# Interleaving the input transposes and weight splits with the first attention layer's projection groups, and regrouping the hand-over between the two attention layers

A Trainium2 kernel in raw Bass, reviewed for correctness before it was run.

## The reference

~~~python
import numpy as np
import jax
import jax.numpy as jnp
def _softmax(x, axis=-1):
    return jax.nn.softmax(x, axis=axis)
def _gelu(x):
    return jax.nn.gelu(x, approximate=True)
def _silu(x):
    return jax.nn.silu(x)
def _sigmoid(x):
    return jax.nn.sigmoid(x)
def _layernorm(x, axis=-1, eps=1e-05):
    m = jnp.mean(x, axis=axis, keepdims=True)
    v = jnp.var(x, axis=axis, keepdims=True)
    return (x - m) / jnp.sqrt(v + eps)
def _scatter_add(tgt, idx, src, axis=0):
    return tgt.at[idx].add(src)
def _segment_sum(src, seg, n):
    return jax.ops.segment_sum(src, seg, n)
kernel_name = 'mk_adj_resnorm_d4_adj_r2_622e81'
def setup_inputs(seed: int=0):
    np.random.seed(seed)
    _w = jnp.asarray
    def _rec_inputs():
        import jax
        import jax.numpy as jnp
        _gk = jax.random.key(seed)
        x = -0.0002928 + 1 * jax.random.normal(jax.random.fold_in(_gk, 1), (2048, 256), jnp.float32)
        _a = jax.random.bernoulli(jax.random.fold_in(_gk, 2), 0.000976562, (2048, 2048))
        _af = _a.astype(jnp.float32)
        adj = _af
        return (x, adj)
    x, adj = _rec_inputs()
    def _L0_gnn_setup():
        import jax, jax.numpy as jnp
        import numpy as np
        N = 4096
        D = 256
        L = 2
        NEG_SLOPE = 0.01
        def _gat_layer(x, W, adj):
            proj = x @ W
            Wh, Ws = jnp.split(proj, 2, axis=-1)
            scores = Wh @ Ws.T
            a = jax.nn.softmax(scores, axis=-1) * adj
            out = a @ Wh
            out = out + x
            return jax.nn.leaky_relu(out, NEG_SLOPE)
        key = jax.random.key(seed)
        k1, k2, k3 = jax.random.split(key, 3)
        inputs = jax.random.normal(k1, (N, D), dtype=jnp.float32)
        adj = jax.random.randint(k2, (N, N), 0, 2).astype(jnp.float32)
        W_stack = jax.random.normal(k3, (L, D, 2 * D), dtype=jnp.float32) * (1.0 / np.sqrt(D))
        return {'inputs': inputs, 'adj': adj, 'W_stack': W_stack}
    _L0_gnn_all = _L0_gnn_setup()
    _L0_gnn_in = {k: v for k, v in _L0_gnn_all.items() if k in ('W_stack',)}
    del _L0_gnn_all
    def _L1_gnn_setup():
        import jax, jax.numpy as jnp
        import numpy as np
        N = 4096
        DIN = 256
        DOUT = 256
        key = jax.random.key(seed)
        k1, k2, k3 = jax.random.split(key, 3)
        H_in = jax.random.normal(k1, (N, DIN), dtype=jnp.float32)
        u = jax.random.uniform(k2, (N, N), dtype=jnp.float32)
        upper = (u < 0.005).astype(jnp.float32)
        upper = jnp.triu(upper, k=1)
        A = upper + upper.T
        limit = np.sqrt(6.0 / (DIN + DOUT)).astype(np.float32)
        W = jax.random.uniform(k3, (DIN, DOUT), dtype=jnp.float32, minval=-limit, maxval=limit)
        return {'H_in': H_in, 'A': A, 'W': W}
    _L1_gnn_all = _L1_gnn_setup()
    _L1_gnn_in = {k: v for k, v in _L1_gnn_all.items() if k in ('W',)}
    del _L1_gnn_all
    def _L2_gnn_setup():
        import jax, jax.numpy as jnp
        import numpy as np
        N = 8192
        F_IN = 256
        F_OUT = 256
        key = jax.random.key(seed)
        k = jax.random.split(key, 6)
        h = jax.random.normal(k[0], (N, F_IN), dtype=jnp.float32)
        adj = jax.random.uniform(k[1], (N, N), dtype=jnp.float32)
        W_neigh = jax.random.normal(k[2], (F_OUT, F_IN), dtype=jnp.float32) * (1.0 / np.sqrt(F_IN))
        b_neigh = jax.random.normal(k[3], (F_OUT,), dtype=jnp.float32) * 0.01
        W_self = jax.random.normal(k[4], (F_OUT, F_IN), dtype=jnp.float32) * (1.0 / np.sqrt(F_IN))
        b_self = jax.random.normal(k[5], (F_OUT,), dtype=jnp.float32) * 0.01
        return {'h': h, 'adj': adj, 'W_neigh': W_neigh, 'b_neigh': b_neigh, 'W_self': W_self, 'b_self': b_self}
    _L2_gnn_all = _L2_gnn_setup()
    _L2_gnn_in = {k: v for k, v in _L2_gnn_all.items() if k in ('W_neigh', 'b_neigh', 'W_self', 'b_self')}
    del _L2_gnn_all
    def _L3_gnn_setup():
        import jax, jax.numpy as jnp
        import numpy as np
        N, NFEAT, NHID = (5000, 256, 128)
        key = jax.random.key(seed)
        k_x, k_adj, k_w1, k_b1, k_w2, k_b2 = jax.random.split(key, 6)
        x = jax.random.normal(k_x, (N, NFEAT), dtype=jnp.float32)
        adj = jax.random.uniform(k_adj, (N, N), dtype=jnp.float32)
        s1 = 1.0 / np.sqrt(NHID)
        s2 = 1.0 / np.sqrt(NFEAT)
        W1 = jax.random.uniform(k_w1, (NFEAT, NHID), minval=-s1, maxval=s1, dtype=jnp.float32)
        b1 = jax.random.uniform(k_b1, (NHID,), minval=-s1, maxval=s1, dtype=jnp.float32)
        W2 = jax.random.uniform(k_w2, (NHID, NFEAT), minval=-s2, maxval=s2, dtype=jnp.float32)
        b2 = jax.random.uniform(k_b2, (NFEAT,), minval=-s2, maxval=s2, dtype=jnp.float32)
        return {'x': x, 'adj': adj, 'W1': W1, 'b1': b1, 'W2': W2, 'b2': b2}
    _L3_gnn_all = _L3_gnn_setup()
    _L3_gnn_in = {k: v for k, v in _L3_gnn_all.items() if k in ('W1', 'b1', 'W2', 'b2')}
    del _L3_gnn_all
    return {'x': x, 'adj': adj, 'L0_gnn_W_stack': _L0_gnn_in['W_stack'], 'L1_gnn_W': _L1_gnn_in['W'], 'L2_gnn_W_neigh': _L2_gnn_in['W_neigh'], 'L2_gnn_b_neigh': _L2_gnn_in['b_neigh'], 'L2_gnn_W_self': _L2_gnn_in['W_self'], 'L2_gnn_b_self': _L2_gnn_in['b_self'], 'L3_gnn_W1': _L3_gnn_in['W1'], 'L3_gnn_b1': _L3_gnn_in['b1'], 'L3_gnn_W2': _L3_gnn_in['W2'], 'L3_gnn_b2': _L3_gnn_in['b2']}
def reference(x, adj, L0_gnn_W_stack, L1_gnn_W, L2_gnn_W_neigh, L2_gnn_b_neigh, L2_gnn_W_self, L2_gnn_b_self, L3_gnn_W1, L3_gnn_b1, L3_gnn_W2, L3_gnn_b2):
    import jax
    import jax.numpy as jnp
    def _L0_gnn_ref(inputs, adj, W_stack):
        import jax, jax.numpy as jnp
        import numpy as np
        N = 4096
        D = 256
        L = 2
        NEG_SLOPE = 0.01
        def _gat_layer(x, W, adj):
            proj = x @ W
            Wh, Ws = jnp.split(proj, 2, axis=-1)
            scores = Wh @ Ws.T
            a = jax.nn.softmax(scores, axis=-1) * adj
            out = a @ Wh
            out = out + x
            return jax.nn.leaky_relu(out, NEG_SLOPE)
        x = inputs
        for l in range(W_stack.shape[0]):
            x = _gat_layer(x, W_stack[l], adj)
        return x
    def _L1_gnn_ref(H_in, A, W):
        import jax, jax.numpy as jnp
        import numpy as np
        N = 4096
        DIN = 256
        DOUT = 256
        A_ = A + jnp.eye(A.shape[0], dtype=A.dtype)
        d_inv_sqrt = jax.lax.rsqrt(A_.sum(axis=1))
        A_norm = A_ * d_inv_sqrt[:, None] * d_inv_sqrt[None, :]
        H_out = jnp.matmul(jnp.matmul(A_norm, H_in), W)
        return jax.nn.relu(H_out)
    def _L2_gnn_ref(h, adj, W_neigh, b_neigh, W_self, b_self):
        import jax, jax.numpy as jnp
        import numpy as np
        N = 8192
        F_IN = 256
        F_OUT = 256
        deg = jnp.sum(adj, axis=1, keepdims=True) + 1e-05
        adj_norm = adj / deg
        h_neigh = adj_norm @ h
        out = h_neigh @ W_neigh.T + b_neigh + h @ W_self.T + b_self
        return jax.nn.relu(out)
    def _L3_gnn_ref(x, adj, W1, b1, W2, b2):
        import jax, jax.numpy as jnp
        import numpy as np
        N, NFEAT, NHID = (5000, 256, 128)
        h = jax.nn.relu(adj @ (x @ W1) + b1)
        out = adj @ (h @ W2) + b2
        return out
    x = _layernorm(x + _L0_gnn_ref(x, adj, L0_gnn_W_stack), axis=-1)
    x = _layernorm(x + _L1_gnn_ref(x, adj, L1_gnn_W), axis=-1)
    x = _layernorm(x + _L2_gnn_ref(x, adj, L2_gnn_W_neigh, L2_gnn_b_neigh, L2_gnn_W_self, L2_gnn_b_self), axis=-1)
    x = _layernorm(x + _L3_gnn_ref(x, adj, L3_gnn_W1, L3_gnn_b1, L3_gnn_W2, L3_gnn_b2), axis=-1)
    return x
_drawn_inputs = setup_inputs
def setup_inputs(seed=0):
    import zlib
    import numpy as np
    out = dict(_drawn_inputs(seed))
    spreads = {}
    factors = {'L0_gnn_W_stack': 4.859, 'L2_gnn_b_neigh': 8.0, 'L2_gnn_b_self': 8.0}
    for name, (base, spread) in spreads.items():
        noise = np.random.default_rng([zlib.crc32(name.encode()), seed]).standard_normal(out[name].shape)
        drawn = base * np.exp(spread * noise) if base else spread * noise
        out[name] = jnp.asarray(drawn.astype(out[name].dtype))
    for name, factor in factors.items():
        out[name] = (out[name] * factor).astype(out[name].dtype)
    return out
~~~

## The kernel before

This version passed the check below.

Parts that the change does not touch are left out, as marked.

~~~python
from contextlib import ExitStack
import concourse.bass as bass
from concourse import mybir
F32 = mybir.dt.float32
F32R = mybir.dt.float32r
I32 = mybir.dt.int32
ALU = mybir.AluOpType
ACT = mybir.ActivationFunctionType
AX = mybir.AxisListType
P = 128
LO_BITS = 0xFFF
LN_EPS = 1e-5
DEG_EPS = 1e-5
SLOPE = 0.01
def before(b, u, n=1):
    for _ in range(n):
        b, u = (b, 0) if u else (b - 2, 1)
    return b, u
def after(b, u):
    return (b + 2, 0) if u else (b, 1)
class Signal:
    def __init__(self, sem, base):
# ... lines 23 to 32 left out
def adjacency_resnet(nc, x, adj, w_gat, w_gcn, w_neigh, b_neigh, w_self, b_self, w1, b1, w2, b2, out):
    N, D = x.shape
    NT = N // P
    KT = D // P
    CH = 512
    NCH = N // CH
    TPC = CH // P
    LAYERS = w_gat.shape[0]
    AHEAD = NT // NCH
    PIECES = [(q * TPC, (q + 1) * TPC) for q in range(NCH - 1)] + [(NT - TPC, NT - 2), (NT - 2, NT)]
    HID = w1.shape[1]
# ... lines 44 to 47 left out
    xs_dram = nc.dram_tensor("features_scratch", (N, D), F32, kind="Internal").ap()
    rs_dram = nc.dram_tensor("self_term_scratch", (N, D), F32, kind="Internal").ap()
# ... lines 50 to 52 left out
    with ctx:
        def sem(name):
            return ctx.enter_context(nc.semaphore(name))
        def sb(name, shape, dt=F32, scope=ctx):
            return scope.enter_context(nc.sbuf_tensor(name, shape, dt))
# ... lines 58 to 131 left out
        scores = ctx.enter_context(nc.psum_tensor("scores", [P, N], F32))
        tb = [ctx.enter_context(nc.psum_tensor(f"tb{i}", [P, CH], F32)) for i in range(2)]
        ob0 = ctx.enter_context(nc.psum_tensor("ob0", [P, CH], F32))
        xb0 = ctx.enter_context(nc.psum_tensor("xb0", [P, CH], F32))
# ... lines 136 to 204 left out
        G = [Gat(l) for l in range(LAYERS)]
# ... lines 206 to 257 left out
        C = Agg("block1", D, (w2h, w2l, KT, 2 * D), True, False, False)
        Dg = Agg("block2", D, (w3ah, w3al, KT, HID), True, True, False)
        E = Agg("block3a", HID, (w3bh, w3bl, 1, D), False, False, False)
        F = Agg("block3b", D, None, True, False, True)
# ... lines 262 to 274 left out
        def _(sp):
            per_k = "(k p) n -> p k n"
            for g in range(NCH):
                sp.dma_start(keep[:, g * TPC:(g + 1) * TPC, :], x_all[:, g * TPC:(g + 1) * TPC, :]).then_inc(s_x[g], 16)
                if g == 0:
                    sp.dma_start(wg_raw, w_gat[0].rearrange(per_k, p=P)).then_inc(s_wgraw[0], 16)
            sp.dma_start(wn_raw, w_neigh.rearrange(per_k, p=P)).then_inc(s_wraw, 16)
            sp.dma_start(ws_raw, w_self.rearrange(per_k, p=P)).then_inc(s_wraw, 16)
            sp.dma_start(w1_raw, w_gcn.rearrange(per_k, p=P)).then_inc(s_wraw, 16)
            sp.dma_start(w3a_raw, w1.rearrange(per_k, p=P)).then_inc(s_wraw, 16)
            sp.dma_start(w3b_raw, w2).then_inc(s_wraw, 16)
            sp.dma_start(bsum[:, :], b_neigh[None, :].to_broadcast([P, D])).then_inc(s_bias, 16)
            sp.dma_start(bs_raw, b_self[None, :].to_broadcast([P, D])).then_inc(s_bias, 16)
            for l, g in enumerate(G):
# ... lines 289 to 303 left out
                if l == 0:
                    sp.wait_ge(s_wl, 3)
                    sp.wait_ge(s_w2t, 2)
                    sp.wait_ge(s_bsum, 1)
                else:
# ... lines 309 to 316 left out
            def load_nat(t, c):
                ge(sp, C.tr, 4 * t + c - 3)
                sp.dma_start(nat[c], adj_rows[t][:, c * CH:(c + 1) * CH]).then_inc(C.nat[c].sem, 16)
            def store0(t, c):
                sp.wait_ge(n_new, t + 1)
# ... lines 322 to 390 left out
        def _(pool):
            nc.gpsimd.memset(ident[:, :], 0.0).then_inc(s_id, 1)
            pool.wait_ge(s_id, 1)
            nc.gpsimd.affine_select(out=ident[:, :], in_=ident[:, :], compare_op=ALU.not_equal, fill=1.0, base=0,
# ... lines 395 to 399 left out
            for l, g in enumerate(G):
# ... lines 401 to 419 left out
                def residual(b, u):
                    t = b + u
                    ge(pool, g.z, t + 1)
                    alone(pool, passed["gpsimd"])
                    nc.gpsimd.tensor_tensor(zb[u][:, :], zb[u][:, :], keep[:, t, :], ALU.add).then_inc(g.zx.sem, 1)
                def keep_rows(b, u):
                    if l < LAYERS - 1:
                        ge(pool, g.new, b + u + 1)
                        alone(pool, passed["gpsimd"])
                        nc.gpsimd.tensor_copy(keep[:, b + u, :], xs[u][:, :]).then_inc(g.rows.sem, 1)
                def slot(b, u, main=True, nxt=True, av=True, fin=True):
                    if fin:
                        keep_rows(*before(b, u, 2))
# ... lines 433 to 439 left out
                query(0, 0)
                slot(0, 0, av=False, fin=False)
                ge(pool, g.kept, NCH + 1)
                slot(0, 1, fin=False)
                with pool.Fori(1, NT // 2 - 1) as half:
                    b = 2 * half
                    slot(b, 0)
# ... lines 447 to 449 left out
                slot(NT, 0, main=False, nxt=False)
                slot(NT, 1, main=False, nxt=False, av=False)
            def term(a, b, u):
                t = b + u
                ge(pool, a.r, t + 1)
                if a is Dg:
                    ge(pool, a.rin[u], 8 * b + 16)
                    nc.gpsimd.tensor_tensor(zb[u][:, :], zb[u][:, :], rin[u][:, :], ALU.add).then_inc(a.rb.sem, 1)
                elif a is E:
                    nc.gpsimd.tensor_tensor(zb[u][:, 0:HID], zb[u][:, 0:HID], bhid[:, :], ALU.add).then_inc(a.rb.sem, 1)
                else:
                    nc.gpsimd.tensor_tensor(zb[u][:, :], zb[u][:, :], bout[:, :], ALU.add).then_inc(a.rb.sem, 1)
            pool.wait_ge(s_bt, 32)
            for a in (Dg, E, F):
                with pool.Fori(0, NT // 2) as half:
                    b = 2 * half
                    term(a, b, 0)
                    term(a, b, 1)
        @block.scalar
        def _(act):
            def copy(dst, src, **kw):
                return nc.scalar.activation(dst, src, ACT.Copy, **kw)
            act.wait_ge(s_wgraw[0], 16)
            copy(wg_h[:, :, :], wg_raw).then_inc(s_wgh[0], 1)
            for g in range(NCH):
                for k in range(KT):
                    act.wait_ge(s_x0t, KT * g + k + 1)
                    copy(xtall_h[:, k, g * CH:(g + 1) * CH], tb[k][:, :]).then_inc(s_x0h, 1)
            act.wait_ge(s_wraw, 5 * 16)
            copy(w1h[:, :, :], w1_raw).then_inc(s_wh, 1)
            copy(w3ah[:, :, :], w3a_raw).then_inc(s_wh, 1)
            copy(w3bh[:, :], w3b_raw).then_inc(s_wh, 1)
            for k in range(KT):
                act.wait_ge(s_w2t, k + 1)
                copy(w2h[:, k, :], tb[k][:, :]).then_inc(s_w2h, 1)
            def layer(l, g, previous):
                def weight_hi(n):
                    act.wait_ge(s_wgraw[n], 16)
                    ge(act, g.prod, 4 * NCH + 1)
                    copy(wg_h[:, :, :], wg_raw).then_inc(s_wgh[n], 1)
                act.sem_inc(g.kept.sem, 1)
                def group(i):
                    ge(act, g.kept, i + 1)
                    for o in range(KT):
                        ge(act, g.prod, 4 * i + o + 2)
                        copy(wht_g[:, o, :], scores[:, o * CH:(o + 1) * CH]).then_inc(g.staged.sem, 1)
                    for o in range(KT):
                        ge(act, g.prod, 4 * i + KT + o + 2)
                        if not isinstance(i, int):
                            alone(act, passed["scalar"])
                        copy(wst_h[:, o, bass.ts(i, CH)], scores[:, (KT + o) * CH:(KT + o + 1) * CH])\
                            .then_inc(g.wsh.sem, 1)
                    for h in range(2):
                        if l and h == 0:
                            ge(act, G[l - 1].av, 4 * (NT - 1) + i + 1)
                            if not isinstance(i, int):
                                alone(act, passed["scalar"])
                        ge(act, g.vt, 2 * i + h + 1)
                        if not isinstance(i, int):
                            alone(act, passed["scalar"])
                        copy(val[:, bass.ds(i * TPC + 2 * h, 2), 0:D],
                             tb[h][:, :].rearrange("p (a d) -> p a d", a=2)).then_inc(g.vh.sem, 1)
                group(0)
                if l:
                    previous[0](NT, 1, main=False, av=False)
                with act.Fori(1, NCH) as i:
                    group(i)
                def hi(b, u, c):
                    n = 4 * (b + u) + c
                    ge(act, g.tr, n + 1)
                    ge(act, g.av, n - 3)
                    copy(ringh[c], tb[c % 2][:, :]).then_inc(g.ah.sem, 1)
                def exp(b, u, c):
                    t = b + u
                    if c == 0:
                        ge(act, g.nmax, t + 1)
                        ge(act, g.tr, 4 * t - 4)
                        ge(act, g.rsum, t - 1)
                    cs = slice(c * CH, (c + 1) * CH)
                    nc.scalar.activation(prob[u][:, cs], scores[:, cs], ACT.Exp, bias=nmax[u][:, :],
                                         accum_out=rs[u][:, c:c + 1]).then_inc(g.ex.sem, 1)
                def lo_half(b, u):
                    t = b + u
                    ge(act, g.av, 4 * t + 4)
                    ge(act, g.rinv, t + 1)
                    ge(act, g.z, t)
                    copy(tmp[:, :], ob0[:, D:2 * D], scale=rinv[u][:, :]).then_inc(g.tmp.sem, 1)
                def rows_hi(b, u):
                    if l < LAYERS - 1:
                        t = b + u
                        ge(act, g.xtr, t + 1)
                        alone(act, passed["scalar"])
                        copy(xtall_h[:, :, bass.ts(t, P)],
                             xb0[:, 0:D].rearrange("p (k i) -> p k i", k=KT)).then_inc(g.xth.sem, 1)
                def slot(b, u, main=True, av=True, fin=True):
                    p = before(b, u)
                    if av:
                        hi(*p, 0)
                        hi(*p, 1)
# ... lines 549 to 587 left out
            def n_hi(t, u):
                act.wait_ge(n_xtr, t + 1)
                ge(act, n_prj, t - 1)
                copy(xt_h[u][:, :, :], xb[u][:, 0:D].rearrange("p (k i) -> p k i", k=KT)).then_inc(n_xth, 1)
            def n_moving(t, u):
                act.wait_ge(n_prj, t + 1)
                if not isinstance(t, int):
                    alone(act, passed["scalar"])
                copy(pm[:, t, 0:D], jb[u][:, 0:D], scale=dinv[:, bass.ds(t, 1)]).then_inc(n_ph, 1)
            def keep_adj(t, c):
                ge(act, C.tr, 4 * t + c + 1)
                if not isinstance(t, int):
                    alone(act, passed["scalar"])
                copy(adjt[:, t, c * CH:(c + 1) * CH], tb[c % 2][:, :]).then_inc(C.kept.sem, 1)
            hi(NT - 2, 1, 0)
            hi(NT - 2, 1, 1)
# ... lines 604 to 631 left out
            def parts(k, a):
                w, prev = a.w, aggs[k - 1] if k else None
                def split(q):
                    js = slice(*PIECES[q])
                    ge(act, prev.mm, 4 * (NT - 1) + min(q + 1, NCH))
                    ge(act, prev.pk, js.stop)
                    copy(pm[:, js, 0:w], keep[:, js, 0:w]).then_inc(a.ph.sem, 1)
                def rows_hi(b, u):
                    t = b + u
# ... lines 641 to 646 left out
                def lo_half(b, u):
# ... lines 648 to 654 left out
                    elif a is Dg:
                        kw = {"scale": rdeg[:, bass.ds(t, 1)]}
                    copy(tmp[:, 0:w], ob[u][:, w:2 * w], **kw).then_inc(a.tmp.sem, 1)
                def deviation(b, u):
                    t = b + u
# ... lines 660 to 663 left out
                def keep_proj(b, u):
                    t = b + u
                    if a.proj:
                        width = min(D, a.proj[3])
                        ge(act, a.prj, t + 1)
                        alone(act, passed["scalar"])
                        copy(keep[:, t, 0:width], jb[u][:, 0:width]).then_inc(a.pk.sem, 1)
                return split, rows_hi, lo_half, deviation, keep_proj
            def general():
                for k, a in enumerate(aggs):
                    split, rows_hi, lo_half, deviation, keep_proj = parts(k, a)
                    def hi(t, c):
# ... lines 676 to 679 left out
                        alone(act, passed["scalar"])
                        copy(ringh[c], adjt[:, t, c * CH:(c + 1) * CH]).then_inc(a.ah.sem, 1)
                    def slot(b, u, main=True, nxt=True, ep=True, fin=True, fresh=True):
                        t = b + u
# ... lines 684 to 723 left out
            def exact():
                def front(k, b, u):
# ... lines 726 to 731 left out
                    alone(act, passed["scalar"])
                    copy(stat[u][:, 0:N // 2], adjt[:, t, 0:N // 2]).then_inc(a.front.sem, 1)
                for k, a in enumerate(aggs):
                    _, rows_hi, lo_half, deviation, keep_proj = parts(k, a)
# ... lines 736 to 795 left out
                    front(k + 1, 2, 0)
                    keep_proj(NT - 2, 1)
                    split(4)
            act.wait_ge(s_flag, 1)
            low = act.value_load(anylow[0:1, 0:1])
            with act.If(low > 0):
                general()
            with act.Else():
                exact()
        @block.vector
        def _(dve):
            dve.wait_ge(s_id, 2)
            nc.vector.tensor_copy(identr[:, :], ident[:, :]).then_inc(s_idr, 1)
            def rest(dst, v, h):
                return nc.vector.tensor_tensor(dst, v, h.bitcast(F32), ALU.subtract)
            dve.wait_ge(s_wgh[0], 1)
            rest(wg_l[:, :, :], wg_raw, wg_h[:, :, :]).then_inc(s_wgl[0], 1)
            for g in range(NCH):
                for k in range(KT):
                    dve.wait_ge(s_x0h, KT * g + k + 1)
                    gs = slice(g * CH, (g + 1) * CH)
                    rest(xtall_l[:, k, gs], tb[k][:, :], xtall_h[:, k, gs]).then_inc(s_x0l, 1)
            dve.wait_ge(s_wh, 3)
            rest(w1l[:, :, :], w1_raw, w1h[:, :, :]).then_inc(s_wl, 1)
            rest(w3al[:, :, :], w3a_raw, w3ah[:, :, :]).then_inc(s_wl, 1)
            rest(w3bl[:, :], w3b_raw, w3bh[:, :]).then_inc(s_wl, 1)
            for k in range(KT):
                dve.wait_ge(s_w2h, k + 1)
                rest(w2l[:, k, :], tb[k][:, :], w2h[:, k, :]).then_inc(s_w2l, 1)
            def layer(l, g, previous):
                def weight_lo(n):
                    dve.wait_ge(s_wgh[n], 1)
                    rest(wg_l[:, :, :], wg_raw, wg_h[:, :, :]).then_inc(s_wgl[n], 1)
                def group(i):
                    ge(dve, g.staged, KT * i + KT + 1)
                    nc.vector.tensor_copy(wht[:, :, bass.ts(i, CH)], wht_g[:, :, :]).then_inc(g.kept.sem, 1)
                    for o in range(KT):
                        ge(dve, g.wsh, KT * i + o + 1)
                        rest(wst_l[:, o, bass.ts(i, CH)], scores[:, (KT + o) * CH:(KT + o + 1) * CH],
                             wst_h[:, o, bass.ts(i, CH)]).then_inc(g.wsl.sem, 1)
                    for h in range(2):
                        ge(dve, g.vh, 2 * i + h + 1)
                        two = bass.ds(i * TPC + 2 * h, 2)
                        rest(val[:, two, D:2 * D], tb[h][:, :].rearrange("p (a d) -> p a d", a=2),
                             val[:, two, 0:D]).then_inc(g.vl.sem, 1)
                group(0)
                if l:
                    previous[0](NT, 1, main=False, av=False)
                    previous[1](NT - 2, 0)
                group(1)
                if l:
                    previous[1](NT - 2, 1)
                with dve.Fori(2, NCH) as i:
                    group(i)
                def chunk_max(b, u, c):
                    n = 4 * (b + u) + c
                    ge(dve, g.sc, n + 1)
                    if c == 0:
                        ge(dve, g.nmax, b + u - 1)
                    nc.vector.reduce_max(mx[u][:, c:c + 1], scores[:, c * CH:(c + 1) * CH], AX.X)\
                        .then_inc(g.mx.sem, 1)
                def row_max(b, u):
                    t = b + u
                    ge(dve, g.mx, 4 * t + 4)
                    ge(dve, g.ex, 4 * t - 4)
                    nc.vector.reduce_max(nmax[u][:, :], mx[u][:, :], AX.X, negate=True).then_inc(g.nmax.sem, 1)
                def lo(b, u, c):
                    n = 4 * (b + u) + c
                    ge(dve, g.ah, n + 1)
                    ge(dve, g.av, n - 3)
                    rest(ringl[c], tb[c % 2][:, :], ringh[c]).then_inc(g.al.sem, 1)
                def row_sum(b, u):
                    t = b + u
                    ge(dve, g.ex, 4 * t + 4)
# ... lines 870 to 873 left out
                def degree(b, u):
                    if l == 0:
                        t = b + u
                        ge(dve, g.adj[u], 8 * b + 16)
                        nc.vector.reduce_sum(deg[:, bass.ds(t, 1)], arow[u][:, :], AX.X).then_inc(g.deg.sem, 1)
                def low_bits(b, u):
                    t = b + u
                    if l or (isinstance(t, int) and t >= NT - 2):
# ... lines 882 to 884 left out
                        raw = arow[u][:, :].bitcast(I32)
                        nc.vector.tensor_scalar(raw, raw, LO_BITS, None, ALU.bitwise_and).then_inc(g.low.sem, 1)
                        ge(dve, g.low, t + 1 if l else t - NT + 3)
                        nc.vector.tensor_reduce(bits[:, bass.ds(t, 1)], raw, AX.X, ALU.max).then_inc(g.deg.sem, 1)
                def scaled(b, u):
                    t = b + u
                    ge(dve, g.tmp, t + 1)
                    ge(dve, g.rinv, t + 1)
                    ge(dve, g.new, t - 1)
                    nc.vector.scalar_tensor_tensor(zb[u][:, :], ob0[:, 0:D], rinv[u][:, :], tmp[:, :],
                                                   ALU.mult, ALU.add).then_inc(g.z.sem, 1)
                def finish(b, u):
                    t = b + u
                    ge(dve, g.zx, t + 1)
# ... lines 899 to 904 left out
                    nc.vector.scalar_tensor_tensor(xs[u][:, :], zb[u][:, :], SLOPE, zb[u][:, :],
                                                   ALU.mult, ALU.max).then_inc(g.new.sem, 1)
                def finish2(b, u):
                    t = b + u
                    ge(dve, g.new, t + 1)
                    ge(dve, g.xres[u], 8 * b + 16)
                    nc.vector.tensor_tensor(keep[:, t, :], keep[:, t, :], xres[u][:, :], ALU.add)\
                        .then_inc(g.rows.sem, 1)
                def finish3(b, u):
                    t = b + u
                    ge(dve, g.rows, t + 1)
                    ge(dve, g.aggr, t - 1)
                    alone(dve, passed["vector"])
                    nc.vector.bn_stats(stats[u][:, :], keep[:, t, :]).then_inc(g.stat.sem, 1)
                def finish4(b, u):
                    t = b + u
                    ge(dve, g.stat, t + 1)
                    ge(dve, g.mv, t - 1)
                    alone(dve, passed["vector"])
                    nc.vector.bn_aggr(mvt[u][:, :], stats[u][:, :]).then_inc(g.aggr.sem, 1)
                def finish5(b, u):
                    t = b + u
                    ge(dve, g.aggr, t + 1)
                    nc.vector.tensor_copy(mv[:, t, :], mvt[u][:, :]).then_inc(g.mv.sem, 1)
                def rows_lo(b, u):
                    if l < LAYERS - 1:
                        t = b + u
                        ge(dve, g.xth, t + 1)
                        cols = bass.ts(t, P)
                        rest(xtall_l[:, :, cols], xb0[:, 0:D].rearrange("p (k i) -> p k i", k=KT),
                             xtall_h[:, :, cols]).then_inc(g.xtl.sem, 1)
                def slot(b, u, main=True, av=True, fin=True, last=False):
                    p, pp = before(b, u), before(b, u, 2)
                    norm = fin and l == LAYERS - 1
# ... lines 939 to 964 left out
                    if norm:
                        finish5(*pp)
                    if av:
                        row_sum(*p)
                    if main and not last:
                        degree(b, u)
                    if av:
                        if l and not last:
                            low_bits(*p)
                        scaled(*p)
                slot(0, 0, av=False, fin=False)
                slot(0, 1, fin=False)
                slot(2, 0)
                slot(2, 1)
                with dve.Fori(2, NT // 2 - 1) as half:
                    b = 2 * half
                    slot(b, 0)
                    slot(b, 1)
                slot(NT - 2, 0)
                slot(NT - 2, 1, last=True)
                if l < LAYERS - 1:
                    lo(NT - 2, 1, 0)
                    lo(NT - 2, 1, 1)
                    finish(NT - 2, 0)
                    weight_lo(l + 1)
                    lo(NT - 2, 1, 2)
                    rows_lo(NT - 2, 0)
                    lo(NT - 2, 1, 3)
                    row_sum(NT - 2, 1)
                    scaled(NT - 2, 1)
                    degree(NT - 2, 1)
                return slot, low_bits, (lo, finish, finish2, finish3, finish4, finish5, row_sum, scaled)
            last_layer = None
            for l, g in enumerate(G):
                last_layer = layer(l, g, last_layer)
            lo, finish, finish2, finish3, finish4, finish5, row_sum, scaled = last_layer[2]
            def n_inverse(first, last, times):
                dve.wait_ge(s_sd0, times)
                nc.vector.reciprocal(rstd[:, first:last], sd[:, first:last]).then_inc(s_rstd0, 1)
            def n_rows(t, c):
                if isinstance(t, int):
                    dve.wait_ge(s_rstd0, 1 if t < NT - 2 else 2)
                    if 2 <= t < NCH:
                        ge(dve, G[-1].new, NT - 3 + t)
                ge(dve, n_xtr, t - NCH + 1)
                ge(dve, n_out[c], 4 * (t - c))
                nc.vector.tensor_scalar(nrow[c][:, :], keep[:, t, :], mv[:, t, 0:1], rstd[:, bass.ds(t, 1)],
                                        ALU.subtract, ALU.mult).then_inc(n_new, 1)
            def n_lo(t, u):
                dve.wait_ge(n_xth, t + 1)
                ge(dve, n_prj, t - 1)
                rest(xt_l[u][:, :, :], xb[u][:, 0:D].rearrange("p (k i) -> p k i", k=KT), xt_h[u][:, :, :])\
                    .then_inc(n_xtl, 1)
            def n_moving(t, u):
# ... lines 1019 to 1023 left out
            nc.vector.tensor_reduce(lowbits[:, :], bits[:, :], AX.X, ALU.max).then_inc(s_bits, 1)
            lo(NT - 2, 1, 0)
            nc.vector.tensor_scalar(rdeg[:, :], deg[:, :], DEG_EPS, None, ALU.add).then_inc(s_dpl, 1)
            lo(NT - 2, 1, 1)
            finish(NT - 2, 0)
            dve.wait_ge(s_dpl, 1)
            nc.vector.reciprocal(rdeg[:, :], rdeg[:, :]).then_inc(s_dinv, 1)
# ... lines 1031 to 1075 left out
            def parts(k, a):
                w, prev = a.w, aggs[k - 1] if k else None
                def split(q):
                    js = slice(*PIECES[q])
                    ge(dve, a.ph, q + 1)
                    rest(pm[:, js, w:2 * w], keep[:, js, 0:w], pm[:, js, 0:w]).then_inc(a.pl.sem, 1)
                def rows_lo(b, u):
                    t = b + u
                    if a.proj:
# ... lines 1085 to 1155 left out
            def general():
                for k, a in enumerate(aggs):
                    split, rows_lo, total, residual, norm, self_term = parts(k, a)
                    def lo(t, c):
                        n = 4 * t + c
                        ge(dve, a.ah, n + 1)
                        ge(dve, a.mm, n - 3)
                        rest(ringl[c], adjt[:, t, c * CH:(c + 1) * CH], ringh[c]).then_inc(a.al.sem, 1)
                    def slot(b, u, main=True, nxt=True, ep=True, fin=True, fresh=True):
                        t = b + u
# ... lines 1166 to 1197 left out
            def exact():
# ... lines 1199 to 1206 left out
                for k, a in enumerate(aggs):
# ... lines 1208 to 1259 left out
                    residual(NT - 2, 1)
                    rows_lo(NT - 2, 0)
                    norm(NT - 2, 1)
                    split(2)
                    self_term(NT - 2, 0)
                    back(k + 1, 0, 1)
                    rows_lo(NT - 2, 1)
                    split(3)
                    self_term(NT - 2, 1)
                    split(4)
            dve.wait_ge(s_flag, 1)
            low = dve.value_load(anylow[0:1, 0:1])
            with dve.If(low > 0):
                general()
            with dve.Else():
                exact()
        @block.tensor
        def _(pe):
            def mm(o, l, r, start, stop):
                return nc.tensor.matmul(o, l, r, start=start, stop=stop)
            def exact3(o, pairs):
                terms = [p for sh, sl, mh, ml in pairs for p in ((sh, mh), (sh, ml), (sl, mh))]
                for i, (s, m) in enumerate(terms):
                    last = mm(o, s, m, i == 0, i == len(terms) - 1)
                return last
            pe.wait_ge(s_id, 2)
            for g in range(NCH):
                pe.wait_ge(s_x[g], 16)
                for k in range(KT):
                    ge(pe, s_x0l, KT * (g - 1) + k + 1)
                    for a in range(TPC):
                        last = nc.tensor.transpose(tb[k][:, a * P:(a + 1) * P],
                                                   keep[:, g * TPC + a, k * P:(k + 1) * P], ident[:, :])
                    last.then_inc(s_x0t, 1)
            pe.wait_ge(s_wraw, 5 * 16)
            for k in range(KT):
                pe.wait_ge(s_x0l, KT * (NCH - 1) + k + 1)
                for i, raw in enumerate((wn_raw, ws_raw)):
                    for o in range(KT):
                        at = i * D + o * P
                        last = nc.tensor.transpose(tb[k][:, at:at + P], raw[:, o, k * P:(k + 1) * P], ident[:, :])
                last.then_inc(s_w2t, 1)
            pe.wait_ge(s_w2l, KT)
            def layer(l, g, previous):
                pe.wait_ge(s_wgl[l], 1)
                if l:
                    ge(pe, G[l - 1].ex, 4 * NT)
                pe.sem_inc(g.prod.sem, 1)
                pe.sem_inc(g.wsl.sem, 1)
                pe.sem_inc(g.staged.sem, 1)
                pe.sem_inc(g.vl.sem, 1)
                def project(i):
                    if l:
                        ge(pe, G[l - 1].xtl, TPC * i + TPC)
                    gs = bass.ts(i, CH)
                    for o in range(2 * KT):
                        if o < KT:
                            ge(pe, g.staged, KT * i + 1)
                        else:
                            ge(pe, g.wsl, KT * i + 1)
                        os = slice(o * P, (o + 1) * P)
                        exact3(scores[:, o * CH:(o + 1) * CH],
                               [(wg_h[:, k, os], wg_l[:, k, os], xtall_h[:, k, gs], xtall_l[:, k, gs])
                                for k in range(KT)]).then_inc(g.prod.sem, 1)
                def values(i, h):
                    if h == 0:
                        if l and isinstance(i, int) and i == 0:
                            ge(pe, G[l - 1].al, 4 * NT)
                        ge(pe, g.staged, KT * i + KT + 1)
                        ge(pe, g.vl, 2 * i + 1)
                    for a in range(2):
                        for k in range(KT):
                            at = a * D + k * P
                            last = nc.tensor.transpose(tb[h][:, at:at + P],
                                                       wht_g[:, k, (2 * h + a) * P:(2 * h + a + 1) * P],
                                                       ident[:, :])
                    last.then_inc(g.vt.sem, 1)
                def score(b, u, c):
                    t = b + u
                    if c == 0:
                        ge(pe, g.q, t + 1)
                    if isinstance(t, int) and t == 0:
                        ge(pe, g.wsl, KT * (c + 1) + 1 if c < KT else KT * NCH + 1)
                        ge(pe, g.staged, KT * NCH + 1)
                    ge(pe, g.ex, 4 * t + c - 3)
                    cs = slice(c * CH, (c + 1) * CH)
                    exact3(scores[:, cs], [(whs_h[u][:, k, :], whs_l[u][:, k, :], wst_h[:, k, cs], wst_l[:, k, cs])
                                           for k in range(KT)]).then_inc(g.sc.sem, 1)
                def turn(b, u, c):
                    n = 4 * (b + u) + c
                    ge(pe, g.msk, n + 1)
                    ge(pe, g.al, n - 1)
                    for q in range(TPC):
                        j = c * TPC + q
                        last = nc.tensor.transpose(tb[c % 2][:, q * P:(q + 1) * P], prob[u][:, j * P:(j + 1) * P],
                                                   ident[:, :])
                    last.then_inc(g.tr.sem, 1)
                def attend(b, u, c):
# ... lines 1358 to 1361 left out
                    for q in range(TPC):
# ... lines 1363 to 1365 left out
                        last = mm(ob0[:, 0:D], ringl[c][:, qs], val[:, j, 0:D], False, j == NT - 1)
                    last.then_inc(g.av.sem, 1)
                def rows(b, u):
                    if l < LAYERS - 1:
# ... lines 1370 to 1372 left out
                        for k in range(KT):
                            last = nc.tensor.transpose(xb0[:, k * P:(k + 1) * P], xs[u][:, k * P:(k + 1) * P],
                                                       ident[:, :])
                        last.then_inc(g.xtr.sem, 1)
                def slot(b, u, main=True, av=True, fin=True):
                    p = before(b, u)
                    if main:
                        score(b, u, 0)
                    if av:
                        turn(*p, 0)
                        turn(*p, 1)
                    if main:
                        score(b, u, 1)
                        score(b, u, 2)
                    if fin:
                        rows(*before(b, u, 2))
                    if main:
                        score(b, u, NCH - 1)
                    if av:
                        attend(*p, 0)
                        turn(*p, 2)
                        attend(*p, 1)
                        turn(*p, 3)
                        attend(*p, 2)
                        attend(*p, 3)
                project(0)
                values(0, 0)
                values(0, 1)
                if l:
                    previous[0](NT, 1, main=False, av=False)
                with pe.Fori(1, NCH - 1) as i:
                    project(i)
                    values(i, 0)
                    values(i, 1)
                project(NCH - 1)
                score(0, 0, 0)
                values(NCH - 1, 0)
                values(NCH - 1, 1)
                for c in range(1, NCH):
                    score(0, 0, c)
                ge(pe, g.vl, 2 * NCH + 1)
                slot(0, 1, fin=False)
                slot(2, 0)
                slot(2, 1)
                with pe.Fori(2, NT // 2) as half:
                    b = 2 * half
                    slot(b, 0)
                    slot(b, 1)
                if l < LAYERS - 1:
                    turn(NT - 2, 1, 0)
# ... lines 1423 to 1429 left out
                    attend(NT - 2, 1, 3)
                return slot, turn, attend
            last_layer = None
            for l, g in enumerate(G):
                last_layer = layer(l, g, last_layer)
            _, turn, attend = last_layer
            def n_rows(t, c):
                u = c % 2
# ... lines 1438 to 1493 left out
            def parts(k, a):
# ... lines 1495 to 1506 left out
                def rows(b, u):
                    t = b + u
                    if a.proj:
# ... lines 1510 to 1516 left out
                        last.then_inc(a.xtr.sem, 1)
                def project(b, u):
                    t = b + u
                    if a.proj:
# ... lines 1521 to 1636 left out
_INS = ["x", "adj", "L0_gnn_W_stack", "L1_gnn_W", "L2_gnn_W_neigh", "L2_gnn_b_neigh", "L2_gnn_W_self",
        "L2_gnn_b_self", "L3_gnn_W1", "L3_gnn_b1", "L3_gnn_W2", "L3_gnn_b2"]
def kernel(**inputs):
# ... lines 1640 to 1645 left out
    for name in _INS:
        a = _np.ascontiguousarray(inputs[name])
        arrays[f"in_{name}"] = a
        args.append(nc.dram_tensor(f"in_{name}", a.shape, _mybir.dt.from_np(a.dtype), kind="ExternalInput").ap())
    shape = inputs["x"].shape
    args.append(nc.dram_tensor("out_rows", shape, _mybir.dt.float32, kind="ExternalOutput").ap())
# ... lines 1652 to 1655 left out
~~~

## The change

The start of the kernel used to transpose and split all of x and the weights of the later blocks before any projection ran. The change makes `features(i)` and `weights()` into helpers on TensorE, ScalarE and VectorE. Only groups 0 and 1 run up front, and the rest are slotted between the layer-0 projection groups, so projections start sooner and the two `tb` banks stay busy. In layer 1, the last row tile's transpose and split move behind the second projection group, so TensorE does not stand waiting for that tile to finish.

~~~diff
--- before.py
+++ after.py
@@ -468,21 +468,24 @@
         @block.scalar
         def _(act):
             def copy(dst, src, **kw):
                 return nc.scalar.activation(dst, src, ACT.Copy, **kw)
+            def features(i):
+                for k in range(KT):
+                    act.wait_ge(s_x0t, KT * i + k + 1)
+                    copy(xtall_h[:, k, i * CH:(i + 1) * CH], tb[k][:, :]).then_inc(s_x0h, 1)
+            def weights():
+                act.wait_ge(s_wraw, 5 * 16)
+                copy(w1h[:, :, :], w1_raw).then_inc(s_wh, 1)
+                copy(w3ah[:, :, :], w3a_raw).then_inc(s_wh, 1)
+                copy(w3bh[:, :], w3b_raw).then_inc(s_wh, 1)
+                for k in range(KT):
+                    act.wait_ge(s_w2t, k + 1)
+                    copy(w2h[:, k, :], tb[k][:, :]).then_inc(s_w2h, 1)
+            features(0)
             act.wait_ge(s_wgraw[0], 16)
             copy(wg_h[:, :, :], wg_raw).then_inc(s_wgh[0], 1)
-            for g in range(NCH):
-                for k in range(KT):
-                    act.wait_ge(s_x0t, KT * g + k + 1)
-                    copy(xtall_h[:, k, g * CH:(g + 1) * CH], tb[k][:, :]).then_inc(s_x0h, 1)
-            act.wait_ge(s_wraw, 5 * 16)
-            copy(w1h[:, :, :], w1_raw).then_inc(s_wh, 1)
-            copy(w3ah[:, :, :], w3a_raw).then_inc(s_wh, 1)
-            copy(w3bh[:, :], w3b_raw).then_inc(s_wh, 1)
-            for k in range(KT):
-                act.wait_ge(s_w2t, k + 1)
-                copy(w2h[:, k, :], tb[k][:, :]).then_inc(s_w2h, 1)
+            features(1)
             def layer(l, g, previous):
                 def weight_hi(n):
                     act.wait_ge(s_wgraw[n], 16)
                     ge(act, g.prod, 4 * NCH + 1)
@@ -508,13 +511,22 @@
                         if not isinstance(i, int):
                             alone(act, passed["scalar"])
                         copy(val[:, bass.ds(i * TPC + 2 * h, 2), 0:D],
                              tb[h][:, :].rearrange("p (a d) -> p a d", a=2)).then_inc(g.vh.sem, 1)
-                group(0)
                 if l:
+                    group(0)
+                    group(1)
                     previous[0](NT, 1, main=False, av=False)
-                with act.Fori(1, NCH) as i:
-                    group(i)
+                    with act.Fori(2, NCH) as i:
+                        group(i)
+                else:
+                    group(0)
+                    features(2)
+                    group(1)
+                    features(3)
+                    group(2)
+                    weights()
+                    group(3)
                 def hi(b, u, c):
                     n = 4 * (b + u) + c
                     ge(act, g.tr, n + 1)
                     ge(act, g.av, n - 3)
@@ -807,22 +819,25 @@
             dve.wait_ge(s_id, 2)
             nc.vector.tensor_copy(identr[:, :], ident[:, :]).then_inc(s_idr, 1)
             def rest(dst, v, h):
                 return nc.vector.tensor_tensor(dst, v, h.bitcast(F32), ALU.subtract)
+            def features(i):
+                for k in range(KT):
+                    dve.wait_ge(s_x0h, KT * i + k + 1)
+                    gs = slice(i * CH, (i + 1) * CH)
+                    rest(xtall_l[:, k, gs], tb[k][:, :], xtall_h[:, k, gs]).then_inc(s_x0l, 1)
+            def weights():
+                dve.wait_ge(s_wh, 3)
+                rest(w1l[:, :, :], w1_raw, w1h[:, :, :]).then_inc(s_wl, 1)
+                rest(w3al[:, :, :], w3a_raw, w3ah[:, :, :]).then_inc(s_wl, 1)
+                rest(w3bl[:, :], w3b_raw, w3bh[:, :]).then_inc(s_wl, 1)
+                for k in range(KT):
+                    dve.wait_ge(s_w2h, k + 1)
+                    rest(w2l[:, k, :], tb[k][:, :], w2h[:, k, :]).then_inc(s_w2l, 1)
+            features(0)
             dve.wait_ge(s_wgh[0], 1)
             rest(wg_l[:, :, :], wg_raw, wg_h[:, :, :]).then_inc(s_wgl[0], 1)
-            for g in range(NCH):
-                for k in range(KT):
-                    dve.wait_ge(s_x0h, KT * g + k + 1)
-                    gs = slice(g * CH, (g + 1) * CH)
-                    rest(xtall_l[:, k, gs], tb[k][:, :], xtall_h[:, k, gs]).then_inc(s_x0l, 1)
-            dve.wait_ge(s_wh, 3)
-            rest(w1l[:, :, :], w1_raw, w1h[:, :, :]).then_inc(s_wl, 1)
-            rest(w3al[:, :, :], w3a_raw, w3ah[:, :, :]).then_inc(s_wl, 1)
-            rest(w3bl[:, :], w3b_raw, w3bh[:, :]).then_inc(s_wl, 1)
-            for k in range(KT):
-                dve.wait_ge(s_w2h, k + 1)
-                rest(w2l[:, k, :], tb[k][:, :], w2h[:, k, :]).then_inc(s_w2l, 1)
+            features(1)
             def layer(l, g, previous):
                 def weight_lo(n):
                     dve.wait_ge(s_wgh[n], 1)
                     rest(wg_l[:, :, :], wg_raw, wg_h[:, :, :]).then_inc(s_wgl[n], 1)
@@ -837,17 +852,26 @@
                         ge(dve, g.vh, 2 * i + h + 1)
                         two = bass.ds(i * TPC + 2 * h, 2)
                         rest(val[:, two, D:2 * D], tb[h][:, :].rearrange("p (a d) -> p a d", a=2),
                              val[:, two, 0:D]).then_inc(g.vl.sem, 1)
-                group(0)
                 if l:
-                    previous[0](NT, 1, main=False, av=False)
-                    previous[1](NT - 2, 0)
-                group(1)
-                if l:
-                    previous[1](NT - 2, 1)
-                with dve.Fori(2, NCH) as i:
-                    group(i)
+                    end_tile, end_rows, end_low_bits = previous[0]
+                    group(0)
+                    end_tile(NT - 2, 1)
+                    end_low_bits(NT - 2, 0)
+                    group(1)
+                    end_rows(NT - 2, 1)
+                    end_low_bits(NT - 2, 1)
+                    with dve.Fori(2, NCH) as i:
+                        group(i)
+                else:
+                    group(0)
+                    features(2)
+                    group(1)
+                    features(3)
+                    group(2)
+                    weights()
+                    group(3)
                 def chunk_max(b, u, c):
                     n = 4 * (b + u) + c
                     ge(dve, g.sc, n + 1)
                     if c == 0:
@@ -992,13 +1016,13 @@
                     lo(NT - 2, 1, 3)
                     row_sum(NT - 2, 1)
                     scaled(NT - 2, 1)
                     degree(NT - 2, 1)
-                return slot, low_bits, (lo, finish, finish2, finish3, finish4, finish5, row_sum, scaled)
+                return (finish, rows_lo, low_bits), (lo, finish, finish2, finish3, finish4, finish5, row_sum, scaled)
             last_layer = None
             for l, g in enumerate(G):
                 last_layer = layer(l, g, last_layer)
-            lo, finish, finish2, finish3, finish4, finish5, row_sum, scaled = last_layer[2]
+            lo, finish, finish2, finish3, finish4, finish5, row_sum, scaled = last_layer[1]
             def n_inverse(first, last, times):
                 dve.wait_ge(s_sd0, times)
                 nc.vector.reciprocal(rstd[:, first:last], sd[:, first:last]).then_inc(s_rstd0, 1)
             def n_rows(t, c):
@@ -1282,25 +1306,31 @@
                 for i, (s, m) in enumerate(terms):
                     last = mm(o, s, m, i == 0, i == len(terms) - 1)
                 return last
             pe.wait_ge(s_id, 2)
-            for g in range(NCH):
-                pe.wait_ge(s_x[g], 16)
+            def features(i):
+                pe.wait_ge(s_x[i], 16)
                 for k in range(KT):
-                    ge(pe, s_x0l, KT * (g - 1) + k + 1)
+                    if i == 1:
+                        pe.wait_ge(s_x0l, k + 1)
+                    elif i:
+                        ge(pe, G[0].vl, 2 * i - 1)
                     for a in range(TPC):
                         last = nc.tensor.transpose(tb[k][:, a * P:(a + 1) * P],
-                                                   keep[:, g * TPC + a, k * P:(k + 1) * P], ident[:, :])
+                                                   keep[:, i * TPC + a, k * P:(k + 1) * P], ident[:, :])
                     last.then_inc(s_x0t, 1)
-            pe.wait_ge(s_wraw, 5 * 16)
-            for k in range(KT):
-                pe.wait_ge(s_x0l, KT * (NCH - 1) + k + 1)
-                for i, raw in enumerate((wn_raw, ws_raw)):
-                    for o in range(KT):
-                        at = i * D + o * P
-                        last = nc.tensor.transpose(tb[k][:, at:at + P], raw[:, o, k * P:(k + 1) * P], ident[:, :])
-                last.then_inc(s_w2t, 1)
-            pe.wait_ge(s_w2l, KT)
+            def weights():
+                pe.wait_ge(s_wraw, 5 * 16)
+                ge(pe, G[0].vl, 2 * (NCH - 1) + 1)
+                for k in range(KT):
+                    for i, raw in enumerate((wn_raw, ws_raw)):
+                        for o in range(KT):
+                            at = i * D + o * P
+                            last = nc.tensor.transpose(tb[k][:, at:at + P], raw[:, o, k * P:(k + 1) * P],
+                                                       ident[:, :])
+                    last.then_inc(s_w2t, 1)
+            features(0)
+            features(1)
             def layer(l, g, previous):
                 pe.wait_ge(s_wgl[l], 1)
                 if l:
                     ge(pe, G[l - 1].ex, 4 * NT)
@@ -1310,8 +1340,10 @@
                 pe.sem_inc(g.vl.sem, 1)
                 def project(i):
                     if l:
                         ge(pe, G[l - 1].xtl, TPC * i + TPC)
+                    else:
+                        ge(pe, s_x0l, KT * (i + 1))
                     gs = bass.ts(i, CH)
                     for o in range(2 * KT):
                         if o < KT:
                             ge(pe, g.staged, KT * i + 1)
@@ -1322,10 +1354,14 @@
                                [(wg_h[:, k, os], wg_l[:, k, os], xtall_h[:, k, gs], xtall_l[:, k, gs])
                                 for k in range(KT)]).then_inc(g.prod.sem, 1)
                 def values(i, h):
                     if h == 0:
-                        if l and isinstance(i, int) and i == 0:
+                        if l:
                             ge(pe, G[l - 1].al, 4 * NT)
+                        if not l:
+                            ge(pe, s_x0l, KT * min(i + 2, NCH))
+                            if i == NCH - 1:
+                                ge(pe, s_w2l, KT)
                         ge(pe, g.staged, KT * i + KT + 1)
                         ge(pe, g.vl, 2 * i + 1)
                     for a in range(2):
                         for k in range(KT):
@@ -1394,17 +1430,24 @@
                         attend(*p, 1)
                         turn(*p, 3)
                         attend(*p, 2)
                         attend(*p, 3)
-                project(0)
-                values(0, 0)
-                values(0, 1)
-                if l:
-                    previous[0](NT, 1, main=False, av=False)
-                with pe.Fori(1, NCH - 1) as i:
+                def whole(i):
                     project(i)
                     values(i, 0)
                     values(i, 1)
+                if l:
+                    with pe.Fori(0, NCH - 2) as i:
+                        whole(i)
+                    previous[0](NT, 1, main=False, av=False)
+                    whole(NCH - 2)
+                else:
+                    whole(0)
+                    features(2)
+                    whole(1)
+                    features(3)
+                    whole(2)
+                    weights()
                 project(NCH - 1)
                 score(0, 0, 0)
                 values(NCH - 1, 0)
                 values(NCH - 1, 1)
~~~

## The check

The check is the build for the chip, then a run in the instruction-level simulator with its race detector on. The run must end, and the outputs must be finite and agree with the reference within bounds. The ways it can end:

A. it passes
B. a data race: two accesses to the same memory (SBUF, PSUM or DRAM) that nothing orders, a PSUM bank conflict among them
C. a semaphore race: a wait that different increments can meet, or an increment or clear that is not ordered with a wait and can change what the wait sees
D. deadlock or hang: instructions wait on each other for ever, whether the build finds the cycle, the simulator stops, or the run times out
E. NaN or inf turns up in an output or on the way
F. wrong values: finite, but they differ from the reference by more than the check allows
G. a read of memory that was never written or still holds another tile's data, or an access out of bounds
H. the build refuses the kernel: no space, an operand or instruction that the hardware rules do not allow, or a check of the builder such as low-precision accumulation
I. the chip stops the program with an error

## The review, before the run

Sizes: NT=16, KT=2, NCH=4, TPC=4, two layers. PSUM is full: `scores` takes four banks, and `tb[0]`, `tb[1]`, `ob0` and `xb0` take one each.

**`tb` in layer 0 (most at risk).** `features`, `values` and `weights` now alternate on the same two banks. The TensorE order is f0, f1, whole(0), f2, whole(1), f3, whole(2), weights, project(3), score, values(3).
- f1 waits `s_x0l` ≥ k+1, so f0's bank k has been drained.
- values(0), (1) and (2) wait `KT * min(i + 2, NCH)`, which is 4, 6 and 8. That is exactly f1, f2 and f3 drained, both banks. The wait at h==0 therefore covers h==1.
- f2 and f3 wait `G[0].vl` ≥ `2 * i - 1`, which is 3 and 5. TensorE's own increment plus two per group gives 3 after group 0 and 5 after group 1.
- weights waits vl ≥ 7, which is 1+6. values(3) waits `s_w2l` ≥ 2.

VectorE is always the last reader. It waits on ScalarE's `s_x0h`, `vh` or `s_w2h` first, so waiting on VectorE alone also orders TensorE behind ScalarE's read.

**Order across engines in layer 0.** ScalarE and VectorE both run f0, wg, f1, g0, f2, g1, f3, g2, weights, g3, which matches TensorE.
- TensorE's f1 needs VectorE's f0, which needs ScalarE's f0. All come before the wg split.
- values(0) needs VectorE's f1, which is placed before `layer`.
- project(3) waits staged and wsl ≥ 7, both from group 2.

No cycle appears.

**Operands of project.** `ge(pe, s_x0l, KT * (i + 1))` gives 2, 4, 6 and 8, so the columns of group i are split before use. `wg_h` and `wg_l` are covered by `s_wgl[0]`. Later columns of `xtall` written meanwhile are disjoint.

**`wht_g`.** ScalarE overwrites it in group i after kept ≥ i+1 and after its own vt waits for group i-1. Both readers are finished.

**Raw weight buffers.** They now stay live through three groups. Their declarations are left out, so overlays are the place to distrust. SP waits `s_wl` 3, `s_w2t` 2 and `s_bsum` 1 just before the layer-0 row traffic. This points to an overlay with the adjacency rows, and those waits still cover every reader. An overlay on buffers first written after the scores would be safe too. An overlay on `val`, `wst` or the query tiles would break, but nothing shown suggests one. Nothing that whole(0) to whole(2) needs sits behind that SP wait, so the later `s_wl` blocks nobody in a ring.

**Layer 1.**
- TensorE runs whole(0) and whole(1) in a loop, then rows(15), whole(2) and project(3).
- ScalarE runs g0, g1, rows_hi(15), then g2 and g3.
- VectorE runs g0, finish(15), low bits, g1, rows_lo(15), low bits, then g2 and g3.

rows(15) needs finish(15), which VectorE does after g0. finish(15) needs the Pool residual, which depends only on layer 0. project(i) waits xtl ≥ 4, 8, 12 and 16, and the sixteenth comes from rows_lo(15), before g2. No engine waits on something behind it.

The `G[l - 1].al` wait is now taken on every trip, which is only stricter. ScalarE's val overwrite keeps its `G[l - 1].av` wait of 60+i+1.

**Static against dynamic trips.** `min(i + 2, NCH)` is reached only in layer 0, where i is an int. ScalarE's static group(1) skips `alone`, as static group(0) already did.

**Returned tuples.** VectorE returns `(finish, rows_lo, low_bits)` first, and the consumer index moves from 2 to 1. ScalarE and TensorE still use `previous[0]` as slot. The old VectorE slot(NT, 1) with main and av off should reduce to finish and rows_lo of tile 15, since norm is false in layer 0.

**Semaphore totals.** vl is 9 and kept is 5 per layer, staged and wsl are 9, and prod is 17. All are unchanged, so layer bases hold. Each new wait is on a count raised in order by one engine, plus TensorE's own earlier increment for vl.

**Numerics.** The same products run in the same order, and every transposed `tb` bank is fully written.

Least trusted: the unseen overlays of the raw weight views.

Chances: A 85%, B 5%, C 2%, D 4%, E 0.5%, F 1.5%, G 1%, H 0.7%, I 0.3%.

Forecast: A

## The result

The version passed the check.

## Which parts matter

Each of these was run through the same check:

- the change without its part at lines 1000 to 1302 (from `lo, finish, finish2, finish3, finish4, finish5, row_sum, scaled = last`) of the kernel before: was refused by the build ("IndexError: tuple index out of range /   line 1689, in kernel: adjacency_resnet(nc, *args) /   line 817, in adjacency_resnet: @block.vector")

## Why

**The shared `tb` banks in layer 0.** `features`, `values` and `weights` all write `tb[0]` and `tb[1]`. ScalarE reads each bank first. VectorE reads it after waiting on ScalarE's count, so VectorE's count shows that both reads are done.

With KT=2 and NCH=4, every write by these three helpers after the first `features` call, which has no earlier reader, lies behind such a wait:
- The second `features` call waits `s_x0l` ≥ 1, then ≥ 2, one bank at a time.
- `values(i, 0)` waits `KT * min(i + 2, NCH)`. That is 4, 6 and 8 for groups 0 to 2, which is the `features` call issued just before it.
- `features(2)` and `features(3)` wait `ge(pe, G[0].vl, 2 * i - 1)`, that is 3 and 5: TensorE's own increment plus two per finished group.
- `weights` waits 7, and `values(3, 0)` waits `s_w2l` ≥ 2.

A slip to `KT * (i + 1)` in `values` would let group 0 write the banks while the second batch of features is still being read. A slip to `2 * i - 2` would leave `tb[1]` uncovered. Neither was run.

**Order of the in-order queues in layer 0.** ScalarE and VectorE both run features 0, wg, features 1, group 0, features 2, group 1, features 3, group 2, weights, group 3. TensorE's chain has the same order, and the waits shown among the three are met by the same step or an earlier one on the other engine.

**Operands.** `project(i)` used to rely on all splits being finished up front. It now waits `ge(pe, s_x0l, KT * (i + 1))`, that is 2, 4, 6 and 8, so the columns of group i are split before they are read.

**Layer 1.** TensorE's loop runs groups 0 and 1, whose `xtl` waits are 4 and 8. The last tile's `rows` comes next, since `before(NT, 1, 2)` is (14, 1). ScalarE does `rows_hi` for that tile after group 1 and before group 2, by the placement of its `previous[0]` call (part of that `slot` is left out above). VectorE does `finish` after group 0 and `rows_lo` after group 1. `project(3)` needs `xtl` 16, and VectorE supplies it before its own group 2.

Suppose TensorE had `whole(2)` ahead of `rows`. TensorE would then wait in `values(2, 0)` for `staged` ≥ 7, which comes from ScalarE's group 2. ScalarE would be waiting ahead of group 2, in `rows_hi`, for the transpose that TensorE issues only after `values(2, 0)`. The two would hang (not run).

**The loop's symbolic trip.** Group 0 of layer 1 now runs inside `pe.Fori(0, NCH - 2)`. The old test `isinstance(i, int) and i == 0` would never hold there, so the change to plain `if l:` keeps the `al` wait. Whether the wait is still needed is not settled, because the waits inside `attend` are left out above.

**Returned tuples.** VectorE's `layer` now returns two items, and the consumer reads `last_layer[1]`. The run without the part at lines 1000 to 1302 kept the old index and the old up-front TensorE code. The build refused it with "IndexError: tuple index out of range" under `@block.vector`. This shows that the index must move with the tuple. It shows nothing about the TensorE waits in the same part.

**Not settled.** No run removes a single wait, so which waits are strictly needed is argued from the code. The placement of the raw weight buffers is left out. The pass shows that living longer did them no harm the check can see, not why.

## On a chip

The Trainium skill's page on PSUM says that two engines in one bank and quadrant at once raise an error on the chip; by the code shown, semaphores order the handovers of `tb`, so the argument does not lean on simulated timing. Nothing shown comes from a chip run, and nothing shows whether the new order is faster.

## The review in hindsight

The forecast was right. The step that decided it was putting numbers to the `tb` handover: "which is 4, 6 and 8. That is exactly f1, f2 and f3 drained, both banks", with 3, 5 and 7 on `G[0].vl` and 2 on `s_w2l`. Listing the three engines' orders side by side closed the layer-0 hang.

The review also paired the new VectorE tuple with the moved index. The run with a part left out bears that out: the build refuses the old index.

Layer 1 got thinner work. "No engine waits on something behind it" follows a listing and the `xtl` numbers, but ScalarE's wait for the last tile's transpose is not set against TensorE's wait for `staged`. That pair is the one that would hang if `rows` moved one group later. On the `al` wait the review says that it is now taken on every trip and is "only stricter". It does not say that the old test could never hold for a loop variable.

Its doubt about overlays of the raw weights concerns declarations left out above. The pass rules out visible harm and leaves the layout unknown.

## What to carry to other kernels

When up-front work is interleaved into a later phase that shares its PSUM banks, write out each bank's sequence of writers and check that every write waits, directly or through another wait, for every reader of the write just before it, with the real counts. List each engine's in-order sequence side by side and check that no wait is met only by work queued behind another wait that itself needs, directly or through other waits, something queued behind the first. When a static trip moves into a runtime loop, look again at conditions that test for an integer index. When a helper's returned tuple changes length, check every index into it, since the run with a part left out failed at the build on exactly that.
